# A change to a kernel

A Trainium2 kernel in raw Bass for eight cores. Each change is traced through the code before it is run; then its result is given, and at the end why.

## The inputs

From the reference program:

~~~python
kernel_name = 'mk_flamingo_gated_d1_seqx_r8_4e82dc'
~~~

The reference program's inputs, by name, type and shape, before any split over the cores:

~~~text
x: float32 [128, 64, 128]
ctx_1024: float32 [128, 64, 128]
mask_BxS2_bf1: bool [128, 64]
g_xattn: float32 [1]
g_ffn: float32 [1]
L0_xattn_gm: float32 [128]
L0_xattn_bm: float32 [128]
L0_xattn_gl: float32 [128]
L0_xattn_bl: float32 [128]
L0_xattn_Wq: float32 [128, 1024]
L0_xattn_Wk: float32 [128, 1024]
L0_xattn_Wv: float32 [128, 1024]
L0_xattn_Wo: float32 [1024, 128]
L0_ffn_U1: float32 [128, 32]
L0_ffn_V1: float32 [32, 512]
L0_ffn_b1: float32 [512]
L0_ffn_U2: float32 [512, 32]
L0_ffn_V2: float32 [32, 128]
L0_ffn_b2: float32 [128]
~~~

## The kernel

This version passes the check below. Parts that the changes do not touch are left out, as marked.

~~~python
from contextlib import ExitStack
import numpy as np
import concourse.bass as bass
from concourse import mybir
F32 = mybir.dt.float32
F32R = mybir.dt.float32r
BF16 = mybir.dt.bfloat16
U8 = mybir.dt.uint8
ALU = mybir.AluOpType
ACT = mybir.ActivationFunctionType
AX_X = mybir.AxisListType.X
NCORES = 8
P = 128
EPS = 1e-5
MASKED = 3.0e38
WARMING = 15
KEPT_WARM = 2
THIRDS = 3
FIRST = 1
GM, BM, GL, BL, G_XATTN, G_FFN, B1 = 0, 1, 2, 3, 4, 5, 6
GAMMA, BETA, B2 = 0, 1, 2
def flamingo_gated_block(
    nc: bass.Bass,
    kv_in: bass.AP,
    x_in: bass.AP,
    mask: bass.AP,
    wqkT: bass.AP,
    wvT: bass.AP,
    wo: bass.AP,
    cols: bass.AP,
    rows: bass.AP,
    u1: bass.AP,
    v1: bass.AP,
    u2: bass.AP,
    v2: bass.AP,
    out: bass.AP,
):
    NG, _, GB, D = kv_in.shape
    NB = NG * GB
    F = mask.shape[0] // NB
    Q = P - F
    KV = F + Q
    NC = 2 * wqkT.shape[3]
    H = 2 * NC
    DH = P // 2
    R3, DFF = v1.shape
    FC, RANK = u2.shape[1:]
    GT = GB * Q
    TG = GT // P
    HB = NC // 2
    W2 = H * Q // 2
    SCALE = float(DH) ** -0.5
    N_COLS, N_ROWS = cols.shape[1], rows.shape[1]
    assert D == P and Q == DH and W2 == 512 and 2 * GT == 512 and FC == 4 and NG == 4 and TG == 2
    assert R3 == THIRDS * RANK and FC * RANK == P
    def wait(eng, sem, count):
        if count > 0:
            eng.wait_ge(sem, count)
    with ExitStack() as stack:
        def sb(name, shape, dt=F32):
            return stack.enter_context(nc.sbuf_tensor(name, shape, dt))
        def sem(name):
            return stack.enter_context(nc.semaphore(name))
        w_qk = sb("w_qk", [P, 2, NC, D])
        w_vo = sb("w_vo", [P, 2, NC, D])
        raw = sb("raw", [P, NB, D])
        x1 = sb("x1", [P, NB // 2, D])
        kv = sb("kv", [P, 2, GB, D])
        kv_hi = sb("kv_hi", [P, 2, GB, D], F32R)
        kv_lo = sb("kv_lo", [P, 2, GB, D], F32R)
        kvT = sb("kvT", [P, 2, GB, KV])
        latT_hi = sb("latT_hi", [P, 2, GB, Q], F32R)
        latT_lo = sb("latT_lo", [P, 2, GB, Q], F32R)
        a_hi = sb("a_hi", [P, H, D], F32R)
        a_lo = sb("a_lo", [P, H, D], F32R)
        b_hi = sb("b_hi", [P, H, D], F32R)
# ... lines 77 to 93 left out
        b2_gated = sb("b2_gated", [P, D])
        mask_u8 = sb("mask_u8", [P, NB, F], U8)
        mask_add = sb("mask_add", [P, NB, F])
        tanh_g = sb("tanh_g", [P, 2])
        gelu_table = sb("gelu_table", [P, 1])
        var_mul = sb("var_mul", [P, 1])
        var_add = sb("var_add", [P, 1])
        kv_st = sb("kv_st", [P, 2, GB, 6])
        kv_mv = sb("kv_mv", [P, 2, GB, 2])
        kv_w = sb("kv_w", [P, 2, GB])
        kv_r = sb("kv_r", [P, 2, GB])
        x1_st = sb("x1_st", [P, 2, TG, 6])
        x1_mv = sb("x1_mv", [P, 2, TG, 2])
# ... lines 107 to 116 left out
        pt_first = x1[:, :, :].rearrange("p t d -> p (t d)")
        fin = raw[:, 0:NB // 2, :]
        ones = tT[:, 1, 0, 0:4, :].rearrange("p h q -> p (h q)").bitcast(BF16)
        xT_hi = a_lo[:, 0:2 * TG, :].rearrange("p (e t) d -> p e (t d)", e=2)
        xT_lo = a_lo[:, 2 * TG:4 * TG, :].rearrange("p (e t) d -> p e (t d)", e=2)
        r_stack = a_lo[0:R3, 4 * TG:6 * TG, :].rearrange("p (e t) d -> p e (t d)", e=2)
        b_sum = (raw[:, NB // 2:NB // 2 + 4, :], raw[:, NB // 2 + 4:NB // 2 + 8, :], kv[:, 1, :, :], kvT[:, 0, :, :])
        u_last = tT[:, 0, :, :, :].rearrange("p b h q -> p (b h q)").rearrange("p (h b q) -> p h b q", h=H, b=GB)
        s_sb = kv[:, 0, :, :].rearrange("p (e t) d -> p e (t d)", e=2)
        r_mid, r_end = slice(RANK, 2 * RANK), slice(2 * RANK, R3)
        def of_unit(tile, n):
            return tile[:, 4 * n:4 * (n + 1), :]
        def tiles_of(i):
            first = TG * i if i < NG - 1 else TG * (NG - 1) + i - (NG - 1)
            return range(first, first + (TG if i < NG - 1 else 1))
        def in_pair(i):
            first = tiles_of(i)[0] % TG
            return min(i, NG - 1) % 2, slice(first, first + len(tiles_of(i)))
        def by_head(bank):
            return bank[:, :].rearrange("p (c d) -> p c d", d=D)
        bank = [stack.enter_context(nc.psum_tensor(f"bank{n}", [P, 512], F32)) for n in range(8)]
        sc_bank, tr_bank, u_bank, t_bank, y_bank = bank[0:2], bank[2:4], bank[4:6], bank[6], bank[7]
        FOLD_A = bank[0:4]
        T0_BANKS = [bank[n] for n in (4, 5, 6, 7)]
        T0_ON_ACT = (0, 2, 4, 5, 6)
        KVT_BANKS = [t_bank, tr_bank[0], y_bank, t_bank]
        FOLD_B = [bank[n] for n in (4, 5, 7, 5)]
        XT_BANKS = [t_bank, t_bank, t_bank, y_bank, y_bank]
        YN_BANKS = [t_bank, t_bank, y_bank]
        Y_LAST = bank[0:2]
        H_BANKS = [(bank[n], bank[n + 1]) for n in (2, 2, 2, 0)]
        s_bank = bank[4]
        O_BANKS = [bank[n] for n in (5, 5, 5, 5, 6)]
        raw_in = [sem(f"raw_in{n}") for n in range(3)]
        wqk_in = [sem(f"wqk_in{n}") for n in range(2)]
        wvo_in = sem("wvo_in")
        cols_in = sem("cols_in")
        rows_in = sem("rows_in")
        mask_in = sem("mask_in")
        ffn_w_in = sem("ffn_w_in")
        x_in_done = sem("x_in_done")
        ones_done = sem("ones_done")
        ident_zero = sem("ident_zero")
        ident_done = sem("ident_done")
        var_consts = sem("var_consts")
        gates_done = sem("gates_done")
        b2_done = sem("b2_done")
        mask_done = sem("mask_done")
        ln_stats = sem("ln_stats")
        ln_mean_var = sem("ln_mean_var")
        ln_var = sem("ln_var")
        ln_rstd = sem("ln_rstd")
        z_done = sem("z_done")
        kv_scaled = sem("kv_scaled")
        kv_done = sem("kv_done")
        kv_hi_done = sem("kv_hi_done")
        kv_lo_done = sem("kv_lo_done")
        kvT_done = sem("kvT_done")
        kvT_out = sem("kvT_out")
        latT_hi_done = sem("latT_hi_done")
        latT_lo_done = sem("latT_lo_done")
        fold_a = sem("fold_a")
        a_hi_done = sem("a_hi_done")
        a_lo_done = sem("a_lo_done")
        fold_b = sem("fold_b")
        b_hi_done = sem("b_hi_done")
        b_lo_done = sem("b_lo_done")
        t0_done = sem("t0_done")
        t0_out_act = sem("t0_out_act")
        t0_out_dve = sem("t0_out_dve")
        t_done = sem("t_done")
        t_out = sem("t_out")
        scores_done = sem("scores_done")
        masked = sem("masked")
        max_done = sem("max_done")
        exp_done = sem("exp_done")
        rsum_done = sem("rsum_done")
        probs_done = sem("probs_done")
        pT_done = sem("pT_done")
        pT_hi_done = sem("pT_hi_done")
        pT_lo_done = sem("pT_lo_done")
        u_done = sem("u_done")
        u_hi_done = sem("u_hi_done")
        u_lo_done = sem("u_lo_done")
        y_done = sem("y_done")
        yT_out = sem("yT_out")
        y_nat = sem("y_nat")
        b_sum_done = sem("b_sum_done")
        y_last_done = sem("y_last_done")
        x1_done = sem("x1_done")
        x1_stats = sem("x1_stats")
        x1_mean_var = sem("x1_mean_var")
        x1_var = sem("x1_var")
        x1_rstd = sem("x1_rstd")
        half_done = sem("half_done")
        xhat_done = sem("xhat_done")
        x1_b2_done = sem("x1_b2_done")
        xT_done = sem("xT_done")
        xT_hi_done = sem("xT_hi_done")
        xT_lo_done = sem("xT_lo_done")
        ffn_hi_done = sem("ffn_hi_done")
        ffn_lo_done = sem("ffn_lo_done")
        r_done = sem("r_done")
        r_hi_done = sem("r_hi_done")
        r_lo_done = sem("r_lo_done")
        h_done = sem("h_done")
        s_done = sem("s_done")
        s_out = sem("s_out")
        gelu_done = sem("gelu_done")
        o_done = sem("o_done")
        fin_done = sem("fin_done")
        stored = sem("stored")
        RAW_OF = (0, 1, 2, 2)
        block = stack.enter_context(nc.Block())
        @block.sync
        def _(sp):
            sp.dma_start(raw[:, 0:GB, :], kv_in[0]).then_inc(raw_in[0], 16)
            sp.dma_start(col[:, :], cols).then_inc(cols_in, 16)
            sp.dma_start(w_qk[:, :, NC // 2:NC, :], wqkT[1]).then_inc(wqk_in[1], 16)
            sp.dma_start(raw[:, GB:2 * GB, :], kv_in[1]).then_inc(raw_in[1], 16)
            for i, w in enumerate((wvT, wo)):
                sp.dma_start(w_vo[:, i, :, :], w).then_inc(wvo_in, 16)
            sp.dma_start(raw[:, 2 * GB:NB, :].rearrange("p (g b) d -> p g b d", b=GB),
                         kv_in[2:NG].rearrange("g p b d -> p g b d")).then_inc(raw_in[2], 16)
            sp.wait_ge(fold_a, 4)
            for dst, src in ((u1_sb[:, :], u1), (v1_sb, v1), (u2_sb[:, :, :], u2), (v2_sb[:, :], v2)):
                sp.dma_start(dst, src).then_inc(ffn_w_in, 16)
            sp.wait_ge(u_done, 2 * FIRST)
            sp.dma_start(x1[:, :, :], x_in).then_inc(x_in_done, 16)
            for i in range(NG + 1):
                tiles = slice(tiles_of(i)[0], tiles_of(i)[-1] + 1)
                sp.wait_ge(fin_done, i + 1)
                sp.dma_start(out[:, tiles, :], fin[:, tiles, :]).then_inc(stored, 16)
            sp.wait_ge(stored, 16 * (NG + 1))
        @block.tensor
        def _(pe):
            def split3(dst, w_hi, w_lo, m_hi, m_lo, first=True, last=True):
                pe.matmul(dst, w_hi, m_hi, start=first, stop=False)
                pe.matmul(dst, w_hi, m_lo, start=False, stop=False)
                return pe.matmul(dst, w_lo, m_hi, start=False, stop=last)
            def fold(dst, n, j, left, right):
                c, rows_of = 4 * (n // 2) + j, slice(DH * (n % 2), DH * (n % 2 + 1))
                return pe.matmul(dst[:, j * P:(j + 1) * P], left[rows_of, c, :], right[rows_of, c, :],
                                 start=True, stop=True)
            def kv_transposes(g):
                pe.wait_ge(z_done, g + 1)
                if g == 0:
                    pe.wait_ge(ident_done, 1)
                if g == 1:
                    pe.wait_ge(a_lo_done, 3)
                elif g == 2:
                    pe.wait_ge(b_lo_done, 4)
                elif g == 3:
                    pe.wait_ge(t_out, NC * (g - 1))
                for b in range(GB):
                    mm = pe.transpose(KVT_BANKS[g][:, b * P:(b + 1) * P], raw[:, GB * g + b, :], ident[:, :])
                mm.then_inc(kvT_done, 1)
            def t_pair(dst, g, p):
                for n in range(2):
                    h = 2 * p + n
                    mm = split3(dst[:, n * GT:(n + 1) * GT], a_hi[:, h, :], a_lo[:, h, :],
                                latT_hi[:, g % 2, :, :].rearrange("p b q -> p (b q)"),
                                latT_lo[:, g % 2, :, :].rearrange("p b q -> p (b q)"))
                return mm
            def t_first(p):
                if p == 0:
                    pe.wait_ge(latT_lo_done, 1)
                if p % 2 == 0:
                    pe.wait_ge(a_lo_done, p // 2 + 1)
                if p == 2:
                    pe.wait_ge(kvT_out, 2)
                elif p >= 4:
                    pe.wait_ge(t0_out_act if p % 2 == 0 else t0_out_dve, (p - 4) // 2 + 1)
                t_pair(T0_BANKS[p % 4], 0, p).then_inc(t0_done, 1)
            def scores(s, h):
                g, k = s // GB, s % GB
                if g == 0:
                    if k == 0:
                        pe.wait_ge(t0_out_act, 2 if h == 0 else len(T0_ON_ACT))
                        pe.wait_ge(t0_out_dve, 2 if h == 0 else NC - len(T0_ON_ACT))
                elif k == 0 and h == 0:
                    pe.wait_ge(t_out, NC * g)
                wait(pe, exp_done, 2 * (s - 1) + h + 1)
                for n in range(HB):
# ... lines 301 to 305 left out
            def t_beside(g, p):
                if p == 0:
# ... lines 308 to 310 left out
                    elif g == 2:
                        pe.wait_ge(t_out, NC)
                    else:
                        pe.wait_ge(kvT_out, 2 * g + 2)
                else:
                    pe.wait_ge(t_out, NC * (g - 1) + p)
                    if p == NC - 2:
                        wait(pe, x1_done, g - 2)
                t_pair(t_bank, g, p).then_inc(t_done, 1)
            def u_half(s, h):
                e, b = s // GB % 2, s % GB
                if s == 0 and h == 0:
                    pe.wait_ge(kv_done, 1)
                elif h == 0 and (s == FIRST or b == 0):
                    pe.wait_ge(kv_lo_done, s // GB + 1)
                pe.wait_ge(pT_lo_done, 2 * s + h + 1)
                if s == 0:
                    pe.wait_ge(b_lo_done, 4 if h else 1)
                wait(pe, u_lo_done if s <= NB - GB else u_hi_done, 2 * (s - 1) + h + 1)
                half = slice(h * W2, (h + 1) * W2)
                if s < FIRST:
                    mm = pe.matmul(u_bank[h][:, :], kv[:, 0, b, :], pt_first[:, half], start=True, stop=True)
                else:
                    mm = split3(u_bank[h][:, :], kv_hi[:, e, b, :], kv_lo[:, e, b, :], pt_hi[:, half], pt_lo[:, half])
                mm.then_inc(u_done, 1)
            def p_transposes(s, h):
                if s == 0 and h == 0:
                    pe.wait_ge(kvT_out, 4)
                wait(pe, pT_lo_done, 2 * (s - 1) + h + 1)
                pe.wait_ge(probs_done, 2 * s + h + 1)
                for n in range(HB):
                    mm = pe.transpose(tr_bank[h][:, n * P:(n + 1) * P], probs[:, s % 2, HB * h + n, :], ident[:, :])
                mm.then_inc(pT_done, 1)
            def y_quarter(g, c):
                if c == 0:
                    wait(pe, yT_out, g)
                    if g == 0:
                        pe.wait_ge(b_lo_done, 4)
                        pe.wait_ge(kvT_out, 6)
                pe.wait_ge(u_lo_done, 2 * GB * (g + 1) - (1 if c < 2 else 0))
                for h in range(H // 4 * c, H // 4 * (c + 1)):
                    mm = split3(y_bank[:, 0:GT], b_hi[:, h, :], b_lo[:, h, :],
# ... lines 353 to 357 left out
            def y_transposes(g):
                pe.wait_ge(yT_out, g + 1)
                if g == 0:
                    pe.wait_ge(t_out, NC * (g + 2) + 6)
                elif g == 1:
                    pe.wait_ge(xT_lo_done, 1)
                for t in range(TG):
                    mm = pe.transpose(YN_BANKS[g][:, t * P:(t + 1) * P], yT[:, t * P:(t + 1) * P], ident[:, :])
                mm.then_inc(y_nat, 1)
            def y_last(t, n):
                pe.wait_ge(u_hi_done, 2 * (NB - GB + 2 * (t + 1)) - 1 + n)
                if n == 0:
                    pe.wait_ge(exp_done, 2 * NB - 1 + t)
                    pe.wait_ge(b_sum_done, 4)
                for h in range(H // 2 * n, H // 2 * (n + 1)):
                    mm = pe.matmul(Y_LAST[t][:, 0:D],
                                   u_last[:, h, 2 * t:2 * t + 2, :].rearrange("p b q -> p (b q)"), b_sum[h // 4][:, h % 4, :],
                                   start=(h == 0), stop=(h == H - 1))
                if n == 1:
                    mm.then_inc(y_last_done, 1)
            def x_transposes(i):
                pe.wait_ge(xhat_done, i + 1)
                if i == 0:
                    pe.wait_ge(t_out, NC * (NG - 1))
                elif i < NG - 1:
                    pe.wait_ge(r_lo_done, i)
                elif i == NG:
                    pe.wait_ge(xT_lo_done, NG)
                for tile in tiles_of(i):
                    t = tile % TG
                    mm = pe.transpose(XT_BANKS[i][:, t * P:(t + 1) * P], xhat[:, tile, :], ident[:, :])
                mm.then_inc(xT_done, 1)
            def r_product(g):
                if g == 0:
                    pe.wait_ge(ffn_lo_done, 2)
                    pe.wait_ge(x1_done, 2)
                pe.wait_ge(xT_lo_done, g + 1 if g < NG - 1 else NG + 1)
                split3(XT_BANKS[g][0:R3, GT:2 * GT], u1_hi[:, :], u1_lo[:, :], xT_hi[:, g % 2, :],
                       xT_lo[:, g % 2, :]).then_inc(r_done, 1)
            def h_half(g, n):
                if n == 0:
                    pe.wait_ge(r_lo_done, g + 1)
                if g == 0:
                    pe.wait_ge(pT_lo_done, 2 * NB - 1 + n)
                elif g == 3:
                    pe.wait_ge(x1_done, NG + n)
                else:
                    pe.wait_ge(gelu_done, FC * (g - 1) + 2 * (n + 1))
                for i in range(2):
# ... lines 407 to 410 left out
            def s_product(g):
                pe.wait_ge(gelu_done, FC * (g + 1))
                if g == 0:
                    pe.wait_ge(u_hi_done, 2 * NB - 1)
                else:
                    pe.wait_ge(s_out, g)
                for c in range(FC):
                    mm = pe.matmul(s_bank[c * RANK:(c + 1) * RANK, 0:GT], u2_sb[:, c, :], gelu[:, g % 2, c, :],
                                   start=True, stop=True)
                mm.then_inc(s_done, 1)
            def ffn_out(i):
                pe.wait_ge(s_out, i + 1)
                if i == 0:
                    pe.wait_ge(u_hi_done, 2 * NB)
                elif i < NG:
                    pe.wait_ge(fin_done, i)
                for tile in tiles_of(i):
                    t = tile % TG
                    mm = pe.matmul(O_BANKS[i][:, t * P:(t + 1) * P], s_sb[:, in_pair(i)[0], t * P:(t + 1) * P],
                                   v2_sb[:, :], start=True, stop=True)
                mm.then_inc(o_done, 1)
            def b_fold(m):
                if m == 0:
                    pe.wait_ge(wvo_in, 32)
                    pe.wait_ge(t0_out_act, 4)
                else:
                    pe.wait_ge(b_lo_done, 2)
                    pe.wait_ge(t0_out_dve, NC - len(T0_ON_ACT))
                for j in range(4):
                    for n in (2 * m, 2 * m + 1):
                        mm = fold(FOLD_B[n], n, j, w_vo[:, 0, :, :], w_vo[:, 1, :, :])
                        if j == 3:
                            mm.then_inc(fold_b, 1)
            def a_fold(m):
                pe.wait_ge(wqk_in[m], 16)
                for j in range(4):
                    for n in (2 * m, 2 * m + 1):
                        mm = fold(FOLD_A[n], n, j, w_qk[:, 0, :, :], w_qk[:, 1, :, :])
                        if j == 3:
                            mm.then_inc(fold_a, 1)
            def keep_warm(n):
                for _ in range(n):
                    pe.matmul(y_bank[:, :], ones[:, 0:P], ones[:, :], start=True, stop=True)
# ... lines 454 to 638 left out
        def _(act):
            def kvT_rows(g):
                return KVT_BANKS[g][:, :].rearrange("p (b f) -> p b f", b=GB)
            def latents(g):
                e = g % 2
                wait(act, scores_done, 2 * GB * (g - 1))
                if g == 0:
                    act.wait_ge(cols_in, 16)
                act.wait_ge(kvT_done, g + 1)
                act.activation(latT_hi[:, e, :, :], kvT_rows(g)[:, :, F:KV], ACT.Identity, scale=col[:, GL:GL + 1],
                               bias=col[:, BL:BL + 1]).then_inc(latT_hi_done, 1)
                act.activation(kvT[:, e, :, F:KV], kvT_rows(g)[:, :, F:KV], ACT.Identity, scale=col[:, GL:GL + 1],
                               bias=col[:, BL:BL + 1]).then_inc(kvT_out, 1)
            def context(g):
                act.activation(kvT[:, g % 2, :, 0:F], kvT_rows(g)[:, :, 0:F], ACT.Identity, scale=col[:, GM:GM + 1],
                               bias=col[:, BM:BM + 1]).then_inc(kvT_out, 1)
            def a_hi_part(n):
                act.wait_ge(fold_a, n + 1)
                act.activation(of_unit(a_hi, n), by_head(FOLD_A[n]), ACT.Copy, scale=SCALE).then_inc(a_hi_done, 1)
            def t_to_sbuf(src, e, p):
                return act.activation(tT[:, e, :, 2 * p:2 * p + 2, :].rearrange("p b h q -> p h b q"),
                                      src[:, :].rearrange("p (h b q) -> p h b q", h=2, b=GB), ACT.Copy)
            def t_first(p):
                act.wait_ge(t0_done, p + 1)
                t_to_sbuf(T0_BANKS[p % 4], 0, p).then_inc(t0_out_act, 1)
            def t_beside(g, p):
                if p == 0:
                    wait(act, scores_done, 2 * GB * (g - 1))
                act.wait_ge(t_done, NC * (g - 1) + p + 1)
                t_to_sbuf(t_bank, g % 2, p).then_inc(t_out, 1)
            def exp_half(s, h):
                e = s % 2
                act.wait_ge(max_done, 2 * s + h + 1)
                wait(act, pT_done, 2 * (s - 2) + h + 1)
                for n in range(HB):
                    c = HB * h + n
                    mm = act.activation(probs[:, e, c, :], sc_bank[h][:, n * P:(n + 1) * P], ACT.Exp,
                                        bias=neg_max[:, e, c:c + 1], accum_out=sums[:, e, c:c + 1])
                mm.then_inc(exp_done, 1)
            def pt_hi_half(s, h):
                wait(act, u_done, 2 * (s - 1) + h + 1)
                act.wait_ge(pT_done, 2 * s + h + 1)
                act.activation(pt_hi[:, h * W2:(h + 1) * W2], tr_bank[h][:, :], ACT.Copy).then_inc(pT_hi_done, 1)
            def u_hi_half(s, h):
                if s == 2 * GB and h == 0:
                    act.wait_ge(y_done, 1)
                if s == NB - GB and h == 0:
                    act.wait_ge(scores_done, 2 * (NB - GB))
                act.wait_ge(u_done, 2 * s + h + 1)
                heads = slice(H // 2 * h, H // 2 * (h + 1))
                dst = u_hi[:, s // GB % 2, heads, s % GB, :] if s < NB - GB else u_last[:, heads, s % GB, :]
                act.activation(dst, u_bank[h][:, :].rearrange("p (h q) -> p h q", q=Q), ACT.Copy).then_inc(u_hi_done, 1)
            def y_to_sbuf(g):
                act.wait_ge(y_done, g + 1)
                wait(act, y_nat, g)
                act.activation(yT[:, :], y_bank[:, 0:GT], ACT.Copy).then_inc(yT_out, 1)
            def b_hi_part(n):
                act.wait_ge(fold_b, n + 1)
                act.activation(of_unit(b_hi, n), by_head(FOLD_B[n]), ACT.Copy).then_inc(b_hi_done, 1)
            def xT_hi_part(i):
                e, t = in_pair(i)
                cols_of = slice(t.start * P, t.stop * P)
                act.wait_ge(xT_done, i + 1)
                act.activation(xT_hi[:, e, cols_of], XT_BANKS[i][:, cols_of], ACT.Copy).then_inc(xT_hi_done, 1)
            def r_hi_part(g):
                act.wait_ge(r_done, g + 1)
                act.activation(r_stack[:, g % 2, :], XT_BANKS[g][0:R3, GT:2 * GT], ACT.Copy).then_inc(r_hi_done, 1)
            def load_exp_table():
                act.wait_ge(half_done, 1)
                act.activation(gelu_table[:, :], minus_half[:, 0:1], ACT.Tanh)
            def gates():
                act.wait_ge(cols_in, 16)
                act.activation(tanh_g[:, :], col[:, G_XATTN:G_FFN + 1], ACT.Tanh).then_inc(gates_done, 1)
            def load_gelu_table():
                act.activation(gelu_table[:, :], tanh_g[:, 0:1], ACT.Gelu_apprx_tanh)
            def gelu_chunk(g, c):
                if c % 2 == 0:
                    act.wait_ge(h_done, 2 * g + c // 2 + 1)
                if c == 0:
                    wait(act, s_done, g - 1)
                act.activation(gelu[:, g % 2, c, :], H_BANKS[g][c // 2][:, (c % 2) * GT:(c % 2 + 1) * GT],
                               ACT.Gelu_apprx_tanh, bias=col[:, B1 + c:B1 + c + 1]).then_inc(gelu_done, 1)
            act.dma_start(w_qk[:, :, 0:NC // 2, :], wqkT[0]).then_inc(wqk_in[0], 16)
            act.dma_start(mask_u8[:, :, :].rearrange("p b f -> p (b f)"),
                          mask.partition_broadcast(P)).then_inc(mask_in, 16)
            act.dma_start(row[:, :, :], rows).then_inc(rows_in, 16)
            load_exp_table()
            a_hi_part(0)
            latents(0)
            context(0)
            a_hi_part(1)
            a_hi_part(2)
            a_hi_part(3)
            t_first(0)
            t_first(2)
            t_first(4)
            t_first(5)
            t_first(6)
            exp_half(0, 0)
            b_hi_part(0)
            b_hi_part(1)
            latents(1)
            context(1)
            exp_half(0, 1)
            b_hi_part(2)
            t_beside(1, 0)
            exp_half(1, 0)
            t_beside(1, 1)
            exp_half(1, 1)
            b_hi_part(3)
            t_beside(1, 2)
            exp_half(2, 0)
            t_beside(1, 3)
            exp_half(2, 1)
            t_beside(1, 4)
            u_hi_half(0, 0)
            u_hi_half(0, 1)
            pt_hi_half(1, 0)
            t_beside(1, 5)
            pt_hi_half(1, 1)
            exp_half(3, 0)
# ... lines 760 to 863 left out
            xT_hi_part(1)
            pt_hi_half(15, 0)
            u_hi_half(14, 0)
            y_to_sbuf(2)
            u_hi_half(14, 1)
            pt_hi_half(15, 1)
            u_hi_half(15, 0)
            u_hi_half(15, 1)
            r_hi_part(1)
            load_gelu_table()
            gelu_chunk(0, 0)
            gelu_chunk(0, 1)
            gelu_chunk(0, 2)
            gelu_chunk(0, 3)
            xT_hi_part(2)
            xT_hi_part(3)
            gelu_chunk(1, 0)
            gelu_chunk(1, 1)
            r_hi_part(2)
            xT_hi_part(4)
            gelu_chunk(1, 2)
            gelu_chunk(1, 3)
            r_hi_part(3)
            gelu_chunk(2, 0)
            gelu_chunk(2, 1)
            gelu_chunk(2, 2)
            gelu_chunk(2, 3)
            gelu_chunk(3, 0)
            gelu_chunk(3, 1)
            gelu_chunk(3, 2)
            gelu_chunk(3, 3)
        @block.vector
        def _(dve):
            def statistics(g):
                dve.wait_ge(raw_in[RAW_OF[g]], 16)
                for b in range(GB):
                    mm = dve.bn_stats(kv_st[:, g % 2, b, :], raw[:, GB * g + b, :])
                mm.then_inc(ln_stats, 1)
            def mean_var(g):
                dve.wait_ge(ln_stats, g + 1)
                for b in range(GB):
                    mm = dve.bn_aggr(kv_mv[:, g % 2, b, :], kv_st[:, g % 2, b, :])
                mm.then_inc(ln_mean_var, 1)
            def variance(g):
                dve.wait_ge(ln_mean_var, g + 1)
                dve.tensor_scalar(kv_w[:, g % 2, :], kv_mv[:, g % 2, :, 1], var_mul[:, 0:1], var_add[:, 0:1],
                                  ALU.mult, ALU.add).then_inc(ln_var, 1)
            def standardise(g):
                e = g % 2
                dve.wait_ge(ln_rstd, g + 1)
                for b in range(GB):
                    mm = dve.tensor_scalar(raw[:, GB * g + b, :], raw[:, GB * g + b, :], kv_mv[:, e, b, 0:1],
                                           kv_r[:, e, b:b + 1], ALU.subtract, ALU.mult)
                mm.then_inc(z_done, 1)
            def lat_lo(g):
                dve.wait_ge(kvT_out, 2 * g + 1)
                dve.tensor_tensor(latT_lo[:, g % 2, :, :], kvT[:, g % 2, :, F:KV], latT_hi[:, g % 2, :, :].bitcast(F32),
                                  ALU.subtract).then_inc(latT_lo_done, 1)
            def a_lo_part(n):
                dve.wait_ge(a_hi_done, n + 1)
                dve.scalar_tensor_tensor(of_unit(a_lo, n), by_head(FOLD_A[n]), SCALE, of_unit(a_hi, n).bitcast(F32),
                                         ALU.mult, ALU.subtract).then_inc(a_lo_done, 1)
            def b_lo_part(n):
                dve.wait_ge(b_hi_done, n + 1)
                dve.tensor_tensor(of_unit(b_lo, n), by_head(FOLD_B[n]), of_unit(b_hi, n).bitcast(F32),
                                  ALU.subtract).then_inc(b_lo_done, 1)
            def t_first(p):
                dve.wait_ge(t0_done, p + 1)
                dve.tensor_copy(tT[:, 0, :, 2 * p:2 * p + 2, :].rearrange("p b h q -> p h b q"),
                                T0_BANKS[p % 4][:, :].rearrange("p (h b q) -> p h b q", h=2, b=GB)
                                ).then_inc(t0_out_dve, 1)
            def mask_half(s, h):
                if s == 0:
                    dve.wait_ge(mask_done, 1)
                dve.wait_ge(scores_done, 2 * s + h + 1)
                v = sc_bank[h][:, :].rearrange("p (n f) -> p n f", n=HB)[:, :, 0:F]
                dve.tensor_tensor(v, v, mask_add[:, s, :].unsqueeze(1).to_broadcast([P, HB, F]),
                                  ALU.add).then_inc(masked, 1)
            def max_half(s, h):
                dve.wait_ge(masked, 2 * s + h + 1)
                dve.tensor_reduce(neg_max[:, s % 2, HB * h:HB * (h + 1)],
                                  sc_bank[h][:, :].rearrange("p (n f) -> p n f", n=HB), AX_X, ALU.max,
                                  negate=True).then_inc(max_done, 1)
            def rsum_half(s, h):
                dve.wait_ge(exp_done, 2 * s + h + 1)
                half = slice(HB * h, HB * (h + 1))
                dve.reciprocal(rsum[:, s % 2, half], sums[:, s % 2, half]).then_inc(rsum_done, 1)
            def pt_half(s, h):
                wait(dve, u_done, 2 * (s - 1) + h + 1)
                dve.wait_ge(pT_done, 2 * s + h + 1)
                dve.tensor_copy(pt_first[:, h * W2:(h + 1) * W2], tr_bank[h][:, :]).then_inc(pT_lo_done, 1)
            def pt_lo_half(s, h):
                half = slice(h * W2, (h + 1) * W2)
                dve.wait_ge(pT_hi_done, 2 * (s - FIRST) + h + 1)
                dve.tensor_tensor(pt_lo[:, half], tr_bank[h][:, :], pt_hi[:, half].bitcast(F32),
                                  ALU.subtract).then_inc(pT_lo_done, 1)
            def u_lo_half(s, h):
                e, b, heads = s // GB % 2, s % GB, slice(H // 2 * h, H // 2 * (h + 1))
                dve.wait_ge(u_hi_done, 2 * s + h + 1)
                dve.tensor_tensor(u_lo[:, e, heads, b, :], u_bank[h][:, :].rearrange("p (h q) -> p h q", q=Q),
                                  u_hi[:, e, heads, b, :].bitcast(F32), ALU.subtract).then_inc(u_lo_done, 1)
            def add_attention(i):
                tiles = slice(tiles_of(i)[0], tiles_of(i)[-1] + 1)
                if i < NG - 1:
                    dve.wait_ge(y_nat, i + 1)
                    y = YN_BANKS[i][:, 0:GT]
                else:
                    dve.wait_ge(y_last_done, i - (NG - 1) + 1)
                    y = Y_LAST[i - (NG - 1)][:, 0:D]
# ... lines 973 to 975 left out
                dve.scalar_tensor_tensor(x1[:, tiles, :], y.rearrange("p (t d) -> p t d", d=D), tanh_g[:, 0:1],
                                         x1[:, tiles, :], ALU.mult, ALU.add).then_inc(x1_done, 1)
            def x1_statistics(i):
                dve.wait_ge(x1_done, i + 1)
                for tile in tiles_of(i):
                    mm = dve.bn_stats(x1_st[:, in_pair(i)[0], tile % TG, :], x1[:, tile, :])
                mm.then_inc(x1_stats, 1)
            def x1_mean(i):
                dve.wait_ge(x1_stats, i + 1)
                for tile in tiles_of(i):
                    e = in_pair(i)[0]
                    mm = dve.bn_aggr(x1_mv[:, e, tile % TG, :], x1_st[:, e, tile % TG, :])
                mm.then_inc(x1_mean_var, 1)
            def x1_variance(i):
                e, t = in_pair(i)
                dve.wait_ge(x1_mean_var, i + 1)
                dve.tensor_scalar(x1_w[:, e, t], x1_mv[:, e, t, 1], EPS, None, ALU.add).then_inc(x1_var, 1)
            def x1_normalised(i):
                dve.wait_ge(x1_rstd, i + 1)
                for tile in tiles_of(i):
                    e, t = in_pair(i)[0], tile % TG
                    mm = dve.tensor_scalar(xhat[:, tile, :], x1[:, tile, :], x1_mv[:, e, t, 0:1],
                                           x1_r[:, e, t:t + 1], ALU.subtract, ALU.mult)
                mm.then_inc(xhat_done, 1)
            def xT_lo_part(i):
                e, t = in_pair(i)
                cols_of = slice(t.start * P, t.stop * P)
                dve.wait_ge(xT_hi_done, i + 1)
                dve.tensor_tensor(xT_lo[:, e, cols_of], XT_BANKS[i][:, cols_of], xT_hi[:, e, cols_of].bitcast(F32),
                                  ALU.subtract).then_inc(xT_lo_done, 1)
            def ffn_lo():
                dve.wait_ge(ffn_hi_done, 1)
                dve.tensor_tensor(u1_lo[:, :], u1_sb[:, :], u1_hi[:, :].bitcast(F32),
                                   ALU.subtract).then_inc(ffn_lo_done, 1)
                dve.tensor_tensor(v1_stack[r_end, :], v1_sb[r_end, :], v1_stack[r_end, :].bitcast(F32),
                                   ALU.subtract).then_inc(ffn_lo_done, 1)
            def r_lo_part(g):
                dve.wait_ge(r_hi_done, g + 1)
                dve.tensor_tensor(r_stack[r_mid, g % 2, :], XT_BANKS[g][r_mid, GT:2 * GT],
                                  r_stack[r_mid, g % 2, :].bitcast(F32), ALU.subtract).then_inc(r_lo_done, 1)
            def s_to_sbuf(i):
                e, t = in_pair(i)
                cols_of = slice(t.start * P, t.stop * P)
                dve.wait_ge(s_done, min(i, NG - 1) + 1)
                wait(dve, o_done, min(i, NG - 1) - 1)
                dve.tensor_copy(s_sb[:, e, cols_of], s_bank[:, cols_of]).then_inc(s_out, 1)
            def finish(i):
                t = in_pair(i)[1]
                tiles = slice(tiles_of(i)[0], tiles_of(i)[-1] + 1)
                dve.wait_ge(o_done, i + 1)
                dve.wait_ge(x1_b2_done, min(i, NG - 1) + 1)
                o = O_BANKS[i][:, t.start * P:t.stop * P]
                dve.scalar_tensor_tensor(fin[:, tiles, :], o.rearrange("p (t d) -> p t d", d=D), tanh_g[:, 1:2],
                                         x1_b2[:, tiles, :], ALU.mult, ALU.add).then_inc(fin_done, 1)
            dve.memset(ones[:, :], 1.0).then_inc(ones_done, 1)
            dve.memset(var_mul[0:F, :], 1.0)
# ... lines 1032 to 1238 left out
            x1_variance(2)
            x1_variance(3)
            r_lo_part(1)
            x1_normalised(2)
            x1_normalised(3)
            add_attention(4)
            x1_statistics(4)
            x1_mean(4)
            x1_variance(4)
            xT_lo_part(2)
            xT_lo_part(3)
            x1_normalised(4)
            s_to_sbuf(0)
            xT_lo_part(4)
            r_lo_part(2)
            finish(0)
            r_lo_part(3)
            s_to_sbuf(1)
            finish(1)
            s_to_sbuf(2)
            s_to_sbuf(3)
            s_to_sbuf(4)
            finish(2)
            finish(3)
            finish(4)
        @block.gpsimd
        def _(pool):
            def norm_half(s, h):
                pool.wait_ge(rsum_done, 2 * s + h + 1)
                v = probs[:, s % 2, HB * h:HB * (h + 1), :]
                pool.tensor_tensor(v, v, rsum[:, s % 2, HB * h:HB * (h + 1)].unsqueeze(2).to_broadcast([P, HB, KV]),
                                   ALU.mult).then_inc(probs_done, 1)
            def scale_rows(g):
                if g == 0:
                    pool.wait_ge(rows_in, 16)
                pool.wait_ge(z_done, g + 1)
                if g == 2:
                    pool.wait_ge(u_done, 2 * FIRST)
                if g >= 2:
                    pool.wait_ge(kv_lo_done, g - 1)
                pool.tensor_tensor(kv[:, g % 2, :, :], raw[:, GB * g:GB * (g + 1), :],
                                   row[:, GAMMA:GAMMA + 1, :].to_broadcast([P, GB, D]), ALU.mult).then_inc(kv_scaled, 1)
            def shift_rows(g):
                pool.wait_ge(kv_scaled, g + 1)
                pool.tensor_tensor(kv[:, g % 2, :, :], kv[:, g % 2, :, :],
                                   row[:, BETA:BETA + 1, :].to_broadcast([P, GB, D]), ALU.add).then_inc(kv_done, 1)
            def rows_hi(g):
                pool.wait_ge(kv_done, g + 1)
                wait(pool, u_done, 2 * GB * (g - 1))
                pool.tensor_copy(kv_hi[:, g % 2, :, :], kv[:, g % 2, :, :]).then_inc(kv_hi_done, 1)
            def rows_lo(g):
                pool.wait_ge(kv_hi_done, g + 1)
                pool.tensor_tensor(kv_lo[:, g % 2, :, :], kv[:, g % 2, :, :], kv_hi[:, g % 2, :, :].bitcast(F32),
                                   ALU.subtract).then_inc(kv_lo_done, 1)
            def x1_with_b2(g):
                tiles = slice(TG * g, TG * (g + 1))
                if g == 0:
                    pool.wait_ge(b2_done, 1)
                pool.wait_ge(x1_done, g + 1 if g < NG - 1 else NG + 1)
                pool.tensor_tensor(x1_b2[:, tiles, :], x1[:, tiles, :],
                                   b2_gated[:, :].unsqueeze(1).to_broadcast([P, TG, D]), ALU.add).then_inc(x1_b2_done, 1)
            def rstd(g):
                if g == 0:
                    pool.wait_ge(half_done, 1)
                pool.wait_ge(ln_var, g + 1)
                pool.tensor_tensor(kv_r[:, g % 2, :], kv_w[:, g % 2, :], minus_half[:, :], ALU.pow).then_inc(ln_rstd, 1)
            def mask_rows():
                pool.wait_ge(mask_in, 16)
                pool.tensor_scalar(mask_add[:, :, :].rearrange("p b f -> p (b f)"),
                                   mask_u8[:, :, :].rearrange("p b f -> p (b f)"), -1.0, MASKED, ALU.add,
                                   ALU.mult).then_inc(mask_done, 1)
            def b2_gate():
                pool.wait_ge(gates_done, 1)
                pool.wait_ge(rows_in, 16)
                pool.tensor_scalar(b2_gated[:, :], row[:, B2, :], tanh_g[:, 1:2], None, ALU.mult).then_inc(b2_done, 1)
            def ffn_hi():
                pool.wait_ge(ffn_w_in, 64)
                pool.tensor_copy(u1_hi[:, :], u1_sb[:, :])
                pool.tensor_copy(v1_stack[:, :], v1_sb).then_inc(ffn_hi_done, 1)
            def x1_scale(i):
                e, t = in_pair(i)
                pool.wait_ge(x1_var, i + 1)
                pool.tensor_tensor(x1_r[:, e, t], x1_w[:, e, t], minus_half[:, t], ALU.pow).then_inc(x1_rstd, 1)
            def b_sum_part(n):
                heads = slice(4 * n, 4 * (n + 1))
                if n == 0:
                    pool.wait_ge(kvT_done, NG)
                    pool.wait_ge(kv_scaled, NG)
                    pool.wait_ge(b_lo_done, 4)
                elif n == 2:
                    pool.wait_ge(kv_lo_done, NG)
                elif n == 3:
                    pool.wait_ge(scores_done, 2 * (NB - GB))
                pool.tensor_tensor(b_sum[n], b_hi[:, heads, :].bitcast(F32), b_lo[:, heads, :].bitcast(F32),
                                   ALU.add).then_inc(b_sum_done, 1)
            pool.memset(minus_half[:, :], -0.5).then_inc(half_done, 1)
            pool.memset(ident[:, :], 0.0).then_inc(ident_zero, 1)
            pool.wait_ge(ident_zero, 1)
            pool.affine_select(out=ident[:, :], in_=ident[:, :], compare_op=ALU.not_equal, fill=1.0, base=0,
                               pattern=[[-1, P]], channel_multiplier=1).then_inc(ident_done, 1)
            rstd(0)
            mask_rows()
            rstd(1)
            scale_rows(0)
            norm_half(0, 0)
            shift_rows(0)
            norm_half(0, 1)
            rstd(2)
            norm_half(1, 0)
            norm_half(1, 1)
            norm_half(2, 0)
            rows_hi(0)
            rows_lo(0)
            scale_rows(1)
            norm_half(2, 1)
            norm_half(3, 0)
            norm_half(3, 1)
            norm_half(4, 0)
            shift_rows(1)
            norm_half(4, 1)
            norm_half(5, 0)
            rows_hi(1)
            rows_lo(1)
            scale_rows(2)
            shift_rows(2)
            norm_half(5, 1)
            rstd(3)
            norm_half(6, 0)
            norm_half(6, 1)
            rows_hi(2)
            norm_half(7, 0)
            scale_rows(3)
            norm_half(7, 1)
            b_sum_part(0)
            b_sum_part(1)
            ffn_hi()
            norm_half(8, 0)
            norm_half(8, 1)
# ... lines 1377 to 1405 left out
            x1_scale(4)
def kernel(x, ctx_1024, mask_BxS2_bf1, g_xattn, g_ffn, L0_xattn_gm, L0_xattn_bm, L0_xattn_gl, L0_xattn_bl,
           L0_xattn_Wq, L0_xattn_Wk, L0_xattn_Wv, L0_xattn_Wo, L0_ffn_U1, L0_ffn_V1, L0_ffn_b1, L0_ffn_U2,
           L0_ffn_V2, L0_ffn_b2):
    import concourse.bacc as bacc
    from concourse.bass_utils import run_bass_kernel_spmd
    x, ctx, mask = np.asarray(x), np.asarray(ctx_1024), np.asarray(mask_BxS2_bf1)
    B, Q, D = x.shape
    F = ctx.shape[1]
    NB = B // NCORES
    def by_pair_of_heads(w):
        return np.ascontiguousarray(np.asarray(w).reshape(-1, 2, 4, P // 2, D).transpose(1, 3, 0, 2, 4).reshape(P, -1, D))
    def in_halves(*ws):
        return np.ascontiguousarray(np.stack([by_pair_of_heads(w).reshape(P, 2, -1, D) for w in ws]).transpose(2, 1, 0, 3, 4))
    def down(v, n=P):
        return np.broadcast_to(np.asarray(v).reshape(1, -1), (n, np.asarray(v).size))
    cols = np.concatenate([np.asarray(v).reshape(-1, P).T for v in (L0_xattn_gm, L0_xattn_bm, L0_xattn_gl, L0_xattn_bl)]
                          + [down(g_xattn), down(g_ffn), np.asarray(L0_ffn_b1).reshape(-1, P).T], axis=1)
    rows = np.stack([np.concatenate([down(L0_xattn_gm, F), down(L0_xattn_gl, Q)]),
                     np.concatenate([down(L0_xattn_bm, F), down(L0_xattn_bl, Q)]), down(L0_ffn_b2)], axis=1)
    u1, u2 = np.asarray(L0_ffn_U1), np.asarray(L0_ffn_U2)
    shared = {
        "wqkT": in_halves(np.asarray(L0_xattn_Wq).T, np.asarray(L0_xattn_Wk).T),
        "wvT": by_pair_of_heads(np.asarray(L0_xattn_Wv).T), "wo": by_pair_of_heads(L0_xattn_Wo),
        "cols": np.ascontiguousarray(cols), "rows": np.ascontiguousarray(rows),
        "u1": np.tile(u1, (1, THIRDS)), "v1": np.tile(np.asarray(L0_ffn_V1), (THIRDS, 1)),
        "u2": np.ascontiguousarray(u2.reshape(-1, P, u2.shape[1]).transpose(1, 0, 2)),
        "v2": np.tile(np.asarray(L0_ffn_V2), (u2.shape[0] // P, 1)),
    }
    maps = []
    for c in range(NCORES):
        mine = slice(NB * c, NB * (c + 1))
        keys = np.concatenate([ctx[mine], x[mine]], axis=1)
        maps.append({
            "kv_in": np.ascontiguousarray(keys.reshape(-1, 4, P, D).transpose(0, 2, 1, 3)),
            "x_in": np.ascontiguousarray(x[mine].reshape(NB // 2, 2 * Q, D).transpose(1, 0, 2)),
            "mask": np.ascontiguousarray(mask[mine]).view(np.uint8).reshape(-1),
        } | shared)
    nc = bacc.Bacc("TRN2", target_bir_lowering=False)
    names = ["kv_in", "x_in", "mask", "wqkT", "wvT", "wo", "cols", "rows", "u1", "v1", "u2", "v2"]
    args = [nc.dram_tensor(n, maps[0][n].shape, mybir.dt.from_np(maps[0][n].dtype), kind="ExternalInput").ap()
            for n in names]
    out = nc.dram_tensor("out", maps[0]["x_in"].shape, F32, kind="ExternalOutput").ap()
    flamingo_gated_block(nc, *args, out)
    r = run_bass_kernel_spmd(nc, maps, core_ids=list(range(NCORES)))
    return np.concatenate([r.results[c]["out"].transpose(1, 0, 2).reshape(NB, Q, D) for c in range(NCORES)], axis=0)
~~~

## The check

Each version is built for the chip and then run in the instruction-level simulator with its race detector on. The run must end, and the outputs must be finite and agree with the reference within bounds. A version can fail by a data race, a semaphore race, a deadlock, NaN or inf, wrong values, a read of memory that it has not written, or a refusal by the build. The simulator fills memory that was never written with NaN and refuses most reads of bytes that still belong to an earlier tile.

## Change 1, to the kernel above

~~~diff
--- before.py
+++ after.py
@@ -37,7 +37,7 @@
 ):
     NG, _, GB, D = kv_in.shape
     NB = NG * GB
-    F = mask.shape[0] // NB
+    F = mask.shape[1] // NB
     Q = P - F
     KV = F + Q
     NC = 2 * wqkT.shape[3]
@@ -167,6 +167,7 @@
         ln_var = sem("ln_var")
         ln_rstd = sem("ln_rstd")
         z_done = sem("z_done")
+        z_late_done = sem("z_late_done")
         kv_scaled = sem("kv_scaled")
         kv_done = sem("kv_done")
         kv_hi_done = sem("kv_hi_done")
@@ -230,7 +231,8 @@
         block = stack.enter_context(nc.Block())
         @block.sync
         def _(sp):
-            sp.dma_start(raw[:, 0:GB, :], kv_in[0]).then_inc(raw_in[0], 16)
+            for b in (0, 2):
+                sp.dma_start(raw[:, b:b + 2, :], kv_in[0][:, b:b + 2, :]).then_inc(raw_in[0], 16)
             sp.dma_start(col[:, :], cols).then_inc(cols_in, 16)
             sp.dma_start(w_qk[:, :, NC // 2:NC, :], wqkT[1]).then_inc(wqk_in[1], 16)
             sp.dma_start(raw[:, GB:2 * GB, :], kv_in[1]).then_inc(raw_in[1], 16)
@@ -261,6 +263,7 @@
             def kv_transposes(g):
                 pe.wait_ge(z_done, g + 1)
                 if g == 0:
+                    pe.wait_ge(z_late_done, 1)
                     pe.wait_ge(ident_done, 1)
                 if g == 1:
                     pe.wait_ge(a_lo_done, 3)
@@ -720,7 +723,7 @@
                                ACT.Gelu_apprx_tanh, bias=col[:, B1 + c:B1 + c + 1]).then_inc(gelu_done, 1)
             act.dma_start(w_qk[:, :, 0:NC // 2, :], wqkT[0]).then_inc(wqk_in[0], 16)
             act.dma_start(mask_u8[:, :, :].rearrange("p b f -> p (b f)"),
-                          mask.partition_broadcast(P)).then_inc(mask_in, 16)
+                          mask).then_inc(mask_in, 16)
             act.dma_start(row[:, :, :], rows).then_inc(rows_in, 16)
             load_exp_table()
             a_hi_part(0)
@@ -897,6 +900,8 @@
             def statistics(g):
                 dve.wait_ge(raw_in[RAW_OF[g]], 16)
                 for b in range(GB):
+                    if g == 0 and b == 2:
+                        dve.wait_ge(raw_in[0], 32)
                     mm = dve.bn_stats(kv_st[:, g % 2, b, :], raw[:, GB * g + b, :])
                 mm.then_inc(ln_stats, 1)
             def mean_var(g):
@@ -911,7 +916,7 @@
             def standardise(g):
                 e = g % 2
                 dve.wait_ge(ln_rstd, g + 1)
-                for b in range(GB):
+                for b in range(2 if g == 0 else GB):
                     mm = dve.tensor_scalar(raw[:, GB * g + b, :], raw[:, GB * g + b, :], kv_mv[:, e, b, 0:1],
                                            kv_r[:, e, b:b + 1], ALU.subtract, ALU.mult)
                 mm.then_inc(z_done, 1)
@@ -1272,6 +1277,8 @@
                 if g == 0:
                     pool.wait_ge(rows_in, 16)
                 pool.wait_ge(z_done, g + 1)
+                if g == 0:
+                    pool.wait_ge(z_late_done, 1)
                 if g == 2:
                     pool.wait_ge(u_done, 2 * FIRST)
                 if g >= 2:
@@ -1302,6 +1309,12 @@
                     pool.wait_ge(half_done, 1)
                 pool.wait_ge(ln_var, g + 1)
                 pool.tensor_tensor(kv_r[:, g % 2, :], kv_w[:, g % 2, :], minus_half[:, :], ALU.pow).then_inc(ln_rstd, 1)
+            def standardise_late():
+                pool.wait_ge(ln_rstd, 1)
+                for b in (2, 3):
+                    mm = pool.tensor_scalar(raw[:, b, :], raw[:, b, :], kv_mv[:, 0, b, 0:1], kv_r[:, 0, b:b + 1],
+                                            ALU.subtract, ALU.mult)
+                mm.then_inc(z_late_done, 1)
             def mask_rows():
                 pool.wait_ge(mask_in, 16)
                 pool.tensor_scalar(mask_add[:, :, :].rearrange("p b f -> p (b f)"),
@@ -1337,6 +1350,7 @@
             pool.affine_select(out=ident[:, :], in_=ident[:, :], compare_op=ALU.not_equal, fill=1.0, base=0,
                                pattern=[[-1, P]], channel_multiplier=1).then_inc(ident_done, 1)
             rstd(0)
+            standardise_late()
             mask_rows()
             rstd(1)
             scale_rows(0)
@@ -1439,7 +1453,7 @@
         maps.append({
             "kv_in": np.ascontiguousarray(keys.reshape(-1, 4, P, D).transpose(0, 2, 1, 3)),
             "x_in": np.ascontiguousarray(x[mine].reshape(NB // 2, 2 * Q, D).transpose(1, 0, 2)),
-            "mask": np.ascontiguousarray(mask[mine]).view(np.uint8).reshape(-1),
+            "mask": np.ascontiguousarray(down(np.ascontiguousarray(mask[mine]).view(np.uint8))),
         } | shared)
     nc = bacc.Bacc("TRN2", target_bir_lowering=False)
     names = ["kv_in", "x_in", "mask", "wqkT", "wvT", "wo", "cols", "rows", "u1", "v1", "u2", "v2"]
~~~

### Trace

1. The hunks in order.
   - `F = mask.shape[1] // NB`: reads F from the second axis of `mask`.
   - `z_late_done`: one new semaphore.
   - SP: the load of `raw[:, 0:GB, :]` becomes two loads, `raw[:, 0:2, :]` and `raw[:, 2:4, :]`, each with `.then_inc(raw_in[0], 16)`.
   - PE: `kv_transposes(0)` also waits `z_late_done` 1.
   - ACT: the mask load takes `mask` without a partition broadcast.
   - DVE: `statistics(0)` waits `raw_in[0]` 32 before b = 2.
   - DVE: `standardise(0)` covers b = 0, 1 only.
   - Pool: `scale_rows(0)` waits `z_late_done`; new `standardise_late()` works on b = 2, 3 of `raw`, reads `kv_mv` and `kv_r`, and is called after `rstd(0)`.
   - Host: `mask` is built as a `down(...)` array.

2. Mask shape. `mask[mine]` is [NB, F], viewed as bytes. `down` reshapes it to (1, NB*F) and broadcasts to (128, NB*F). `ascontiguousarray` makes it real memory. `mask.shape[1] // NB` is then F. With Q = DH = 64 and P = 128, F = 64, and NB = NG * GB = 16, so the DRAM tensor is [128, 1024] bytes. The destination `mask_u8[:, :, :].rearrange("p b f -> p (b f)")` is [128, 1024] bytes too. The dtype is uint8 on both sides, so the ACT queue makes no cast. Every partition gets the same row as before. `mask_rows` waits `mask_in` 16, and one DMA posts it. This hunk is closed.

3. Shapes of the split load. `kv_in[0]` is [128, 4, 128] and `[:, b:b + 2, :]` is [128, 2, 128], for b = 0 and b = 2. The destinations are `raw[:, 0:2, :]` and `raw[:, 2:4, :]`, disjoint and together the old range. The slowest dim is 128 on both sides, so each DMA spreads over 16 SDMA engines, each posting +1 on `raw_in[0]`. The final value is 32.

4. Waits on `raw_in[0]` by hand. `statistics(g)` begins `dve.wait_ge(raw_in[RAW_OF[g]], 16)`; for g = 0 that is `raw_in[0]` at 16. It then runs `bn_stats` on `raw[:, 0, :]` and `raw[:, 1, :]`, then waits 32 at b = 2, then reads `raw[:, 2, :]` and `raw[:, 3, :]`. The 32 is the total of both loads, so the second pair of reads is sound.
   Does 16 mean that the first load has landed? SP issues the two DMAs back to back, with no wait between them:
   `for b in (0, 2):` / `sp.dma_start(raw[:, b:b + 2, :], kv_in[0][:, b:b + 2, :]).then_inc(raw_in[0], 16)`.
   Both are in flight on one semaphore. Engine 0 can post its +1 for load 0 and its +1 for load 1 while engine 15 still works on load 0. Eight engines finished with both loads give 16 while the other eight hold unlanded rows of `raw[:, 0:2, :]`. The Trainium skill page "DMA: Bandwidth & Descriptors" states this case: with two DMAs in flight on one semaphore, a wait for the first one's count can pass on early completions of the second, and stale partitions were seen; one semaphore per in-flight slot is its rule. The same page says that being on one queue does not order the completions.

5. Is anything else holding the first `bn_stats`? The next SP instruction after the pair is the `col` load, on `cols_in`; it does not gate `raw`. In `statistics` only the wait at 16 stands before b = 0 and b = 1. The wait at 32 comes after those reads have been issued. So the value 16 can be met by increments of either load, and the suspicion stands.
   The other shared DMA semaphores visible differ: `wvo_in` gets 2 × 16 and PE waits 32; `ffn_w_in` gets 4 × 16 and Pool waits 64; `stored` gets 5 × 16 and SP waits 16 * (NG + 1). Each of those waits takes the full total. `raw_in[1]` and `raw_in[2]` have one DMA each. Only `raw_in[0]` is now waited at a partial total.

6. `standardise_late` operands. Pool `tensor_scalar` reads and writes `raw[:, b, :]` in SBUF, with scalars `kv_mv[:, 0, b, 0:1]` and `kv_r[:, 0, b:b + 1]`, both [P, 1] F32 in SBUF. No PSUM operand is involved. The two pointer scalars share a dtype.
   Who wrote them? `kv_mv` comes from `mean_var(0)`, through `ln_mean_var` 1, `variance(0)`, `ln_var` 1 and `rstd(0)`. `kv_r` comes from `rstd(0)` on Pool itself, and `pool.wait_ge(ln_rstd, 1)` waits for its completion. The loaded bytes of `raw[:, 2:4, :]` are covered by the wait at 32 in front of the b = 2 statistics, along that chain. The statistics' own reads are complete before Pool overwrites: `mean_var` waits `ln_stats`, posted by the last `bn_stats`. The DVE standardises slices 0 and 1 and Pool slices 2 and 3, so they do not overlap.

7. Readers of the standardised rows. `kv_transposes(0)` waits `z_done` 1 and `z_late_done` 1. `scale_rows(0)` waits both as well. The late increment is on the b = 3 instruction; both Pool instructions are partition-wise, and each Q7 core handles its own 16 partitions in sequence, so that completion covers b = 2. `fin` reuses `raw[:, 0:8, :]`, but its first write needs `o_done`, far behind the transposes.

8. Later writes to the scalars Pool now reads. `rstd(2)` writes `kv_r[:, 0, :]` on Pool, after `scale_rows(0)` has waited `z_late_done`. `mean_var(2)` writes `kv_mv[:, 0, :, :]` on DVE; formerly its reader `standardise(0)` was wholly on DVE. Is `mean_var(2)` behind `z_late_done`? A wait such as `lat_lo(0)` on `kvT_out` 1 would carry it, through `kvT_done` and PE. The DVE call order there is in lines left out, so this stays unresolved and is not counted.

9. Deadlock check. `standardise_late` waits only for `ln_rstd` 1, posted by the preceding `rstd(0)`. That needs `ln_var` 1, from DVE's `statistics(0)` chain, which needs only the two loads. `mask_rows` follows it and depends on nothing that needs the mask earlier. No cycle appears in the printed lines. PE and Pool both wait `z_late_done` for 1, which is its only increment.

10. Weighing. The fault met first is at the very first DVE read of loaded data: `wait_ge(raw_in[0], 16)` can be satisfied by a mixture of increments from two unordered DMAs. It holds in the program's structure and needs no particular timing for a detector to name it. The possible stale read of `raw[:, 0:2, :]` is its consequence; the question over `kv_mv` comes later and is unproven. The forecast is a refusal for a semaphore race on `raw_in[0]`.

Verdict before the run: it fails with a semaphore race (chance of passing: 5 in 100).

### Result

The version failed with a semaphore race.

~~~text
SemaphoreRace: DVE (I-1733) waits for semaphore $100 raw_in0 >= 16, which can be met by SP (I-52) (incremented it to 16) and also by SP (I-53) (incremented it to 32): on hardware the wait may pass after either.
~~~

## Trying a fix

Step 4 found it: DVE I-1733 is the wait for `raw_in[0]` at 16, and SP I-52 and I-53 are the two loads that raise it to 16 and 32. The second load needs its own semaphore, which keeps the early start on the first two slices.

~~~diff
--- before.py
+++ after.py
@@ -148,5 +148,5 @@
         s_bank = bank[4]
         O_BANKS = [bank[n] for n in (5, 5, 5, 5, 6)]
-        raw_in = [sem(f"raw_in{n}") for n in range(3)]
+        raw_in = [sem(f"raw_in{n}") for n in range(4)]
         wqk_in = [sem(f"wqk_in{n}") for n in range(2)]
         wvo_in = sem("wvo_in")
@@ -232,6 +232,6 @@
         @block.sync
         def _(sp):
-            for b in (0, 2):
-                sp.dma_start(raw[:, b:b + 2, :], kv_in[0][:, b:b + 2, :]).then_inc(raw_in[0], 16)
+            for b, n in ((0, 0), (2, 3)):
+                sp.dma_start(raw[:, b:b + 2, :], kv_in[0][:, b:b + 2, :]).then_inc(raw_in[n], 16)
             sp.dma_start(col[:, :], cols).then_inc(cols_in, 16)
             sp.dma_start(w_qk[:, :, NC // 2:NC, :], wqkT[1]).then_inc(wqk_in[1], 16)
@@ -902,5 +902,5 @@
                 for b in range(GB):
                     if g == 0 and b == 2:
-                        dve.wait_ge(raw_in[0], 32)
+                        dve.wait_ge(raw_in[3], 16)
                     mm = dve.bn_stats(kv_st[:, g % 2, b, :], raw[:, GB * g + b, :])
                 mm.then_inc(ln_stats, 1)
~~~

Each load of group 0 now owns one semaphore, and each wait at 16 takes that load's full count, so neither can be met by the other. `RAW_OF` never names index 3, and one more semaphore should fit. The remaining risk is `mean_var(2)` overwriting `kv_mv[:, 0]` while `standardise_late` reads it; a DVE wait behind `kvT_out` likely orders them, though that call order is left out. Chance of passing: 88 in 100.

The patched version passed the check.

The patch cures the fault: the run confirms that two separate counts end the report on `raw_in0`, but the version was not run on a chip. It costs one more semaphore; both loads stay back to back, and the wait before the first two slices still does not include the second load. The forecast's order over `kv_mv` through `kvT_out` rests on left-out lines, and the pass does not show which wait supplies it.

## Why change 1 failed

A wait for at least a count is safe against an increment that it did not count when that increment is ordered after the wait, or after the increments that it counted. The second load was ordered after neither, and the Trainium skill's page "DMA: Bandwidth & Descriptors" gives the same rule as one semaphore per in-flight slot. Before the change one load filled `raw_in[0]`, so 16 was the full total. On a chip `bn_stats` could read partitions that had not landed; for this kernel that is not run.

The trace in hindsight. The forecast was right, and for the right cause. Step 4 decided it; step 5 ruled out any other guard before the first `bn_stats` and compared the other shared DMA semaphores, whose waits take full totals (32, 64, 80).

Step 8 rested on left-out lines: whether `mean_var(2)` comes behind `z_late_done`. The patched version keeps `standardise_late` and the same `kv_mv` accesses, so the check's pass settles the doubt for the simulated program, though not for a chip. The same pass agrees with steps 2, 6, 7 and 9 on the mask shape, the Pool operands, the readers of `raw` and the absence of a deadlock. Step 9 is too narrow where it says that the `statistics(0)` chain up to `ln_var` needs only the two loads: `variance(0)` also reads `var_mul` and `var_add`. The first `memset` of `var_mul` is on the DVE itself, and the rest of their setup is in lines left out.

To carry over. When one DMA is split into several on one semaphore, check every wait below the new total: unless something orders the later DMA behind that wait, or behind the increments that it counts, its increments can help to meet it. Supply such an order, or give each part that is waited for separately its own semaphore.
